# A change to a kernel

A Trainium2 kernel in raw Bass. Each change is traced through the code before it is run; then its result is given, and at the end why.

## The inputs

The reference program's inputs, by name, type and shape:

~~~text
L0_attn_x: float32 [8, 256, 128]
L0_attn_w_kv_down: float32 [128, 128]
L0_attn_w_kv_up: float32 [128, 2048]
L0_attn_w_q: float32 [128, 1024]
L0_attn_w_out: float32 [1024, 128]
L0_ffn_Wqkv: float32 [6, 128, 3072]
L0_ffn_q_scale: float32 [6, 64]
L0_ffn_k_scale: float32 [6, 64]
L0_ffn_Wo: float32 [6, 1024, 128]
L0_ffn_ln_g: float32 [6, 128]
L0_ffn_ln_b: float32 [6, 128]
L0_ffn_W1: float32 [6, 128, 682]
L0_ffn_b1: float32 [6, 682]
L0_ffn_W2: float32 [6, 341, 128]
L0_ffn_b2: float32 [6, 128]
~~~

## The kernel

This version passes the check below. Parts that the changes do not touch are left out, as marked.

~~~python
import itertools
from contextlib import ExitStack
import numpy as np
import concourse.bass as bass
from concourse import mybir
F32 = mybir.dt.float32
BF16 = mybir.dt.bfloat16
F32R = mybir.dt.float32r
ALU = mybir.AluOpType
ACT = mybir.ActivationFunctionType
AX_X = mybir.AxisListType.X
ds = bass.ds
P = 128
NB, T = 8, 256
TT = T // P
DEPTH = 6
H, D = 16, 64
G, HG = 4, 4
HD = H * D
GW = HG * D
STEPS = NB * G
WIN = 32
LN_EXP = "natural_log_exp_and_others"
INNER = P * 4 * 2 // 3
CW = [P, P, INNER - 2 * P]
PAIRS = NB // 2
# ... lines 27 to 34 left out
KEYS = 2 * WIN
TILES = P // WIN
UNITS = DEPTH * NB
# ... lines 38 to 44 stand in the diff
Q1, Q2, K1, K2, LG, LB, B2, BA, BG, NPAR = 0, 1, 2, 3, 4, 5, 6, 7, 10, 13
CONST = {}
_at = 0
for _name, _n in (("ident", P), ("mask_causal", 3 * P), ("mask_local", 4 * KEYS), ("blk", P),
# ... lines 49 to 52 left out
def constants():
    c = np.zeros((P, NCONST), np.float32)
    def put(name, a):
        at, n = CONST[name]
# ... lines 57 to 78 left out
    scale = base[:, None] ** ((pos[None, :] - T // 2) / (WIN // 2)).astype(np.float64)
# ... lines 80 to 83 left out
def build(nc, x, w_kv_down, w_kv_up, w_q, w_out, Wqkv, q_scale, k_scale, Wo, ln_g, ln_b, W1, b1, W2, b2, const, out):
    with ExitStack() as ctx:
        def sb(name, shape, dt=F32):
            return ctx.enter_context(nc.sbuf_tensor(name, shape, dt))
        def sem(name):
            return ctx.enter_context(nc.semaphore(name))
        consts = sb("consts", [P, NCONST])
        def con(name):
            at, n = CONST[name]
            return consts[:, at:at + n]
        ident = con("ident")
# ... lines 95 to 97 left out
        xs = sb("xs", [P, NB, T + 1])
        attn = sb("attn", [P, NB, T])
        xh = sb("xh", [P, NB, T])
# ... lines 101 to 107 left out
        wo = sb("wo", [P, HD // P, P])
        w1 = sb("w1", [P, 2 * INNER])
        w2 = sb("w2", [P, 3, P])
# ... lines 111 to 113 left out
        gain = sb("gain", [P, 2])
        gate_bias = sb("gate_bias", [P, 3])
        out_bias = sb("out_bias", [P, 4])
# ... lines 117 to 127 left out
        x_rows = zqk[:, 0:2, :, :, :].rearrange("p g a b t -> p (g a b t)").rearrange("p (n c) -> p n c", c=P)
        xn_rows = v_sb[:, 0, :, :].rearrange("p a t -> p (a t)").rearrange("p (n c) -> p n c", c=P)
# ... lines 130 to 132 left out
        spread = probs_t.rearrange("p h c -> p (h c)")[:, 0:HG * TILES * KEYS].rearrange("p (h s c) -> p h s c", h=HG, s=TILES)
# ... lines 134 to 137 left out
        yt = sb("yt", [P, HD // P, T])
        xc = sb("xc", [P, T])
        xc2 = sb("xc2", [P, T])
        ln_v = sb("ln_v", [P, T])
        rstd = sb("rstd", [P, T])
        gate = sb("gate", [P, 3, 2 * T])
        hid = sb("hid", [P, 3, 2 * T])
        tiny = sb("tiny", [P, 2])
# ... lines 146 to 149 left out
        pair_bank = ctx.enter_context(nc.psum_tensor("pair_bank", [P, 2, 512], F32))
        bank = [pair_bank[:, 0, :], pair_bank[:, 1, :]] + [ctx.enter_context(nc.psum_tensor(f"bank{i}", [P, 512], F32)) for i in range(2, 8)]
        B_T, B_M, B_X = bank[2], bank[3], bank[6]
        both = pair_bank[:, :, 0:4 * KEYS].rearrange("p a (k r) -> p a k r", r=KEYS)
        B_S, B_Q, B_K, B_Y, B_N = bank[:4], bank[4], bank[5], bank[6], bank[7]
        names = """const_in x_in small_in wkv_down_in wqk_in wv_in wo_in out_dma
# ... lines 156 to 162 stand in the diff
            scores_done top_ready shifted raised sum_ready part_ready weights_ready turned spread_ready lpv_done lyt_ready
            wo_in0 wo_in1 wo_in2 wo_in3 lwo_done lres_done xc_done xc_ready xc_squared var_done ln_var rstd_ready xh_raw xh_ready
            w1_gate_in w1_up_in w2_in gate_done gate_ready gelu_done up_done hid_ready mlp_done mlp_res""".split()
        S = {n: sem(n) for n in names}
        def after(eng, name, value):
            if not (isinstance(value, int) and value <= 0):
                eng.wait_ge(S[name], value)
# ... lines 170 to 181 left out
        def last_batch(step, ph, slot):
            for g in range(G):
                step(ph, NB - 1, ("s2", "post"), g, 1)
                slot(g - G)
# ... lines 186 to 192 stand in the diff
        def mlp_slot(s, first):
            return s % (2 * G) == first % (2 * G) and first <= s < first + 2 * G * MLPS
# ... lines 195 to 200 stand in the diff
            sp.dma_start(consts[:, :], const).then_inc(S["const_in"], 16)
            sp.dma_start(x_rows[:, :, :], x.rearrange("b (t p) c -> p (b t) c", p=P)).then_inc(S["x_in"], 16)
            sp.dma_start(wdown[:, :], w_kv_down).then_inc(S["wkv_down_in"], 16)
            sp.dma_start(wq, w_q).then_inc(S["wqk_in"], 16)
            sp.dma_start(wk, w_kv_up[:, 0:HD]).then_inc(S["wqk_in"], 16)
            sp.dma_start(wv, w_kv_up[:, HD:2 * HD]).then_inc(S["wv_in"], 16)
            sp.dma_start(wo[:, :, :], w_out.rearrange("(c p) n -> p c n", p=P)).then_inc(S["wo_in"], 16)
            def gate_weights(l):
                sp.dma_start(w1[:, INNER:2 * INNER], W1[ds(l, 1), :, INNER:2 * INNER].rearrange("a p n -> (a p) n")).then_inc(S["w1_gate_in"], 16)
# ... lines 210 to 246 left out
            def slot(s):
# ... lines 248 to 276 left out
                if l:
                    sp.wait_ge(S["gate_done"], 3 * PAIRS * l)
                    gate_weights(l)
                l = layer_begun(s, LAYER + 13)
                if l:
                    sp.wait_ge(S["up_done"], 3 * PAIRS * l)
                    up_weights(l)
                l = layer_begun(s, LAYER + 14)
# ... lines 285 to 291 stand in the diff
            for p in range(PAIRS):
                sp.wait_ge(S["rows_ready"], p + 1)
                b0 = 2 * p
                sp.dma_start(out[b0:b0 + 2, :, :].rearrange("b (t p) c -> p (b t) c", p=P),
                             xn_rows[:, TT * b0:TT * b0 + 2 * TT, :]).then_inc(S["out_dma"], 16)
            sp.wait_ge(S["out_dma"], 16 * PAIRS)
        @block.gpsimd
        def _(pool):
            pool.memset(tiny[:, 0:1], 2.0 ** -64).then_inc(S["tiny_ready"], 1)
# ... lines 301 to 307 left out
            def split_weights(src, g, high, count, done):
# ... lines 309 to 311 left out
                pool.tensor_tensor(w_low[:, :, cols], src[:, :, cols], w_high[:, :, cols].bitcast(F32), ALU.subtract).then_inc(S[done], 1)
# ... lines 313 to 315 left out
            def rotated(m, parity, idx, prod, mark):
                pool.wait_ge(S[prod], m + 1)
                after(pool, "zn_ready", m - 1)
                for half in range(2):
                    a = pool.tensor_tensor(z_raw[:, parity, idx, half, :], rot_u[:, idx, half, :], rot_v[:, idx, 1 - half, :], ALU.add)
# ... lines 321 to 326 stand in the diff
                    pool.wait_ge(S["bound_ready"], s + 4)
                    after(pool, f"z_in{(s + 1) % G}", 16 * 2 * HG * ((s + 1) // G + 1))
                    pool.wait_ge(S["k_summed"], s + 4)
                    normalise(s + 3, 1)
                if one:
                    pool.wait_ge(S["k_square"], s + 5)
                    pool.wait_ge(S["q_square"], s + 5)
                    after(pool, "n_done", s + 4)
                    pool.tensor_tensor(sqs[:, :, :], sq[:, :, 0, :], sq[:, :, 1, :], ALU.add).then_inc(S["sums_ready"], 1)
# ... lines 336 to 338 left out
                if one:
                    rotated(s + 4, s % 2, 0, "q_prod", "q_summed")
                for g in range(G):
                    l = layer_begun(s, LAYER - 7 + g)
                    if l:
# ... lines 344 to 352 stand in the diff
                pool.tensor_copy(x_high[:, 0, :], attn[:, i, :]).then_inc(S["cq_high"], 1)
                pool.wait_ge(S["cq_high"], i + 1)
                pool.tensor_tensor(x_low[:, 0, :], attn[:, i, :], x_high[:, 0, :].bitcast(F32), ALU.subtract).then_inc(S["cq_split"], 1)
                pool.wait_ge(S["latent_ready"], i // 2 + 1)
                after(pool, "v_done", G * i)
                pool.tensor_copy(x_high[:, 1, :], xh[:, i, :]).then_inc(S["ck_high"], 1)
                pool.wait_ge(S["ck_high"], i + 1)
                pool.tensor_tensor(x_low[:, 1, :], xh[:, i, :], x_high[:, 1, :].bitcast(F32), ALU.subtract).then_inc(S["ck_split"], 1)
# ... lines 361 to 366 left out
            for i in range(1, NB):
                split_causal(i)
            pool.wait_ge(S["w_in"], 16 * 3)
# ... lines 370 to 376 stand in the diff
            act.preload_act_table_set(LN_EXP)
            flat = xn_rows[:, :, :].rearrange("p a c -> p (a c)")
            act.wait_ge(S["centred"], 1)
            act.activation(xh[:, :, :].rearrange("p a c -> p (a c)"), flat, ACT.Square).then_inc(S["squared"], 1)
            act.wait_ge(S["tiny_ready"], 2)
            act.wait_ge(S["var_sum"], 1)
            act.activation(stats[:, 2, :], stats[:, 1, :], ACT.Ln, bias=tiny[:, 1:2], scale=1.0 / P).then_inc(S["rstd_ln"], 1)
            act.wait_ge(S["rstd_ln"], 1)
            act.activation(stats[:, 3, :], stats[:, 2, :], ACT.Exp, scale=-0.5).then_inc(S["rstd_row"], 1)
# ... lines 386 to 389 left out
            def exps(n, pair):
                for h in (2 * pair, 2 * pair + 1):
                    act.wait_ge(S["nm_ready"], HG * n + h + 1)
                    at = 0
                    for t, (k0, w) in enumerate(SPANS):
                        a = act.activation(probs[:, h, t * P + k0:t * P + k0 + w], B_S[h][:, at:at + w], ACT.Exp,
                                           bias=nm[:, h, t:t + 1], accum_out=rsum[:, h, t:t + 1])
# ... lines 397 to 411 left out
            def causal(ph, b, has, g, odd):
# ... lines 413 to 427 left out
                if late:
                    j, og = i if g else i - 1, (g - 1) % G
# ... lines 430 to 445 left out
            def rotary_scales(l):
                act.activation(par_rot[:, 0:LG], pars[:, 0:LG, ds(l, 1)].rearrange("p n a -> p (n a)"), ACT.Copy)
                act.activation(par_rot[:, LG:LG + 2], pars[:, Q2:LG:2, ds(l, 1)].rearrange("p n a -> p (n a)"), ACT.Copy, scale=-1.0).then_inc(S["rot_par_ready"], 1)
            def rotary_tables(l, idx):
                act.wait_ge(S["rot_par_ready"], l + 1)
                for part, c2 in enumerate((2 * idx + 1, LG + idx)):
                    j = 2 * idx + part
                    for half, c in enumerate((2 * idx, c2)):
                        m = act.activation(tabs[:, j, half, :], con("rot")[:, j * T:(j + 1) * T], ACT.Copy, scale=par_rot[:, c:c + 1])
                m.then_inc(S[("q_tabs_ready", "k_tabs_ready")[idx]], 1)
            def squares(m, done, src, idx, mark):
# ... lines 457 to 462 stand in the diff
                three, four = active(s, 0, GROUPS), active(s, 1, GROUPS + 1)
                normed = g == 0 and active(s, 2 * G, 2 * G + GROUPS)
                if two and s >= 0:
                    values_out(s + 3)
# ... lines 467 to 488 stand in the diff
                if two:
                    m = s + 3
                    act.wait_ge(S["n_done"], m + 1)
                    act.activation(ln_n(m), B_N[:, :].rearrange("p (a t) -> p a t", a=2), ACT.Ln, bias=tiny[:, 0:1], scale=LNS).then_inc(S["ln_done"], 1)
                    act.wait_ge(S["ln_done"], m + 1)
                    after(act, "zn_ready", m)
                    act.activation(rinv(m), ln_n(m), ACT.Exp, scale=-0.5).then_inc(S["rinv_ready"], 1)
# ... lines 496 to 501 left out
                l = layer_begun(s, LAYER - 4)
                if l:
# ... lines 504 to 522 stand in the diff
                        act.wait_ge(S["gate_done"], 3 * p + c + 1)
                        after(act, "hid_ready", 3 * p + c - 2)
# ... lines 525 to 538 stand in the diff
                l = layer_begun(s, LAYER + 10)
                if l:
                    gate_biases(l)
# ... lines 542 to 546 left out
            rotary_tables(0, 1)
            rotary_tables(0, 0)
            middle(act, causal, 0)
# ... lines 550 to 555 stand in the diff
            pe.wait_ge(S["const_in"], 16)
            pe.wait_ge(S["masks_ready"], 3)
            pe.wait_ge(S["xn_ready"], 1)
            for p in range(PAIRS):
# ... lines 560 to 599 left out
            def weigh_values(n, g, pair, odd):
# ... lines 601 to 603 left out
                for h in (2 * pair, 2 * pair + 1):
                    pt_taken(n, h)
                    f = slice(g * GW + h * D, g * GW + (h + 1) * D)
                    rows, at = slice(D * (h % 2), D * (h % 2) + D), T * pair
                    pe.matmul(B_Y[rows, at:at + T], v_sb[:, odd, 0, f], probs_t[:, h, P:3 * P], start=True, stop=True,
                              tile_position=(0, D * (h % 2)), skip_group_check=True)
                    mm = pe.matmul(B_Y[rows, at + P:at + T], v_sb[:, odd, 1, f], probs_t[:, h, 0:P], start=False, stop=True,
# ... lines 611 to 613 left out
            def project_causal(j, bankx, g, src, mark):
                for half in range(2):
                    cols, dst = slice(g * GW + half * P, g * GW + half * P + P), bankx[:, half * T:(half + 1) * T]
                    pe.matmul(dst, w_high[:, j, cols], x_high[:, src, :], start=True, stop=False)
                    pe.matmul(dst, w_low[:, j, cols], x_high[:, src, :], start=False, stop=False)
                    mm = pe.matmul(dst, w_high[:, j, cols], x_low[:, src, :], start=False, stop=True)
                mm.then_inc(S[mark], 1)
            def causal(ph, b, has, g, odd):
                i = b
                s1, s2, post = ("s1" in has), ("s2" in has), ("post" in has)
                last = s2 and not s1
# ... lines 625 to 630 left out
                if post and s2 and g:
                    after(pe, "zq_ready", n1 if s1 else i * G + G)
                if post and s2 and g == 1:
# ... lines 634 to 642 stand in the diff
                    if not s2:
                        pe.wait_ge(S["c_split_done"], g + 1)
                    after(pe, "zk_ready", n1)
# ... lines 646 to 656 left out
                if s1:
# ... lines 658 to 665 left out
                    for t in range(TT):
                        dst, tokens = B_N[:, t * GW:(t + 1) * GW], slice(t * P, (t + 1) * P)
                        pe.matmul(dst, x_high[:, 1, tokens], w_high[:, 2, cols], start=True, stop=False)
                        pe.matmul(dst, x_high[:, 1, tokens], w_low[:, 2, cols], start=False, stop=False)
                        mm = pe.matmul(dst, x_low[:, 1, tokens], w_high[:, 2, cols], start=False, stop=True)
                    mm.then_inc(S["v_done"], 1)
                if last:
                    queries(g)
                if s2:
# ... lines 675 to 680 stand in the diff
                m.then_inc(S["wo_done"], 1)
            def keys(m):
                g, unit = m % G, m // G
                if m == 0:
                    pe.wait_ge(S["zk_ready"], STEPS)
                if g == 0:
                    pe.wait_ge(S["x_split"], unit + 1)
                if m % LAYER < G:
                    pe.wait_ge(S["split_done"], G * (m // LAYER) + g + 1)
                project(m, 1, B_K, g, unit % 2, "lk_done", ("k_prod", "k_square"))
# ... lines 691 to 701 stand in the diff
                pe.wait_ge(S[f"z_in{g}"], 16 * 2 * HG * (unit + 1))
                after(pe, "weights_ready", n)
                for a in range(2):
                    pe.matmul(bank[a][:, 0:4 * KEYS], ident_b[:, :], mask_b["local"][:, :], start=True, stop=True)
                for pair in range(2):
                    for x in range(2):
                        for tile in range(TILES):
                            j = block_of(tile, x)
                            k0, skip = max(WIN * (j - 1), 0), WIN if j == 0 else 0
                            at = (2 * pair + x) * KEYS
                            for a in range(2):
                                rows = slice(D * a, D * a + D)
                                mm = pe.matmul(bank[a][WIN * tile:WIN * tile + WIN, at + skip:at + KEYS], zqk[rows, g, 0, pair, WIN * j:WIN * j + WIN],
# ... lines 715 to 717 left out
            def turn_windows(n):
                pe.wait_ge(S["weights_ready"], n + 1)
                after(pe, "lyt_ready", n)
                for h in range(HG):
                    m = pe.transpose(B_T[:, h * P:(h + 1) * P], scored[:, h % 2, 2 * (h // 2):2 * (h // 2) + 2, :].rearrange("p x r -> p (x r)"), ident)
                m.then_inc(S["turned"], 1)
            def weigh_windows(n, unit, g, odd):
                pe.wait_ge(S["lv_ready"], n + 1)
                pe.wait_ge(S[f"v_late_in{g}"], 32 * (unit + 1))
                pe.wait_ge(S["spread_ready"], n + 1)
                for pair, tile, a in itertools.product(range(2), range(TILES), range(2)):
                    h, t = 2 * pair + a, tile // 2
                    f = slice(g * GW + h * D, g * GW + (h + 1) * D)
                    y = B_T[D * a:D * a + D, T * pair:T * pair + T].rearrange("p (t x s c) -> p t s x c", t=TT, x=2, s=2)
                    mm = pe.matmul(y[:, t, tile % 2, :, :], (v_sb if tile % 2 else v_late)[:, odd, t, f], spread[:, h, tile, :], start=True, stop=True,
                                   tile_position=(0, D * a), skip_group_check=True)
                mm.then_inc(S["lpv_done"], 1)
            def project(m, j, bankx, g, odd, mark, taken):
                for name in taken:
                    after(pe, name, m)
                for half in range(2):
# ... lines 739 to 741 left out
                    mm = pe.matmul(dst, w_high[:, j, cols], x_low[:, odd, :], start=False, stop=True)
                mm.then_inc(S[mark], 1)
            def values(m, g, odd):
# ... lines 745 to 748 left out
                for t in range(TT):
                    dst, tokens = B_N[:, t * GW:(t + 1) * GW], slice(t * P, (t + 1) * P)
                    pe.matmul(dst, x_high[:, odd, tokens], w_high[:, 2, cols], start=True, stop=False)
                    pe.matmul(dst, x_high[:, odd, tokens], w_low[:, 2, cols], start=False, stop=False)
                    mm = pe.matmul(dst, x_low[:, odd, tokens], w_high[:, 2, cols], start=False, stop=True)
                mm.then_inc(S["lv_done"], 1)
            def slot(s):
# ... lines 756 to 758 left out
                if s == 1:
                    pe.wait_ge(S["spread_zero"], 2)
# ... lines 761 to 764 left out
                if one:
                    keys(s + 4)
                if s == 0:
# ... lines 768 to 784 stand in the diff
                    weigh_windows(s - 1, (s - 1) // G, (s - 1) % G, (s - 1) // G % 2)
                for c in range(3):
                    if mlp_slot(s, 13 + c):
                        p = (s - 13 - c) // (2 * G)
                        b = 2 * p % NB
                        if c == 0:
                            pe.wait_ge(S["xh_ready"], 2 * p + 2)
                            after(pe, "mlp_res", p)
                            if p % PAIRS == 0:
                                pe.wait_ge(S["w1_gate_in"], 16 * (p // PAIRS + 1))
# ... lines 795 to 798 left out
                        at = INNER + c * P
# ... lines 800 to 814 left out
                if mlp_slot(s, 20):
# ... lines 816 to 820 left out
                    for c in range(3):
                        mm = pe.matmul(B_M[:, :], w2[0:CW[c], c, :], hid[0:CW[c], c, :], start=(c == 0), stop=(c == 2))
# ... lines 823 to 836 left out
                if g == 3 and active(s, 7, 7 + GROUPS):
# ... lines 838 to 843 left out
                    pe.matmul(B_M[:, 0:T], con("avg"), xc2[:, :], start=True, stop=True).then_inc(S["var_done"], 1)
            first_batch(causal, 0)
            middle(pe, causal, 0)
            for g in range(G):
                causal(0, NB - 1, ("s2", "post"), g, 1)
            turn(causal, 0, ("post",))
# ... lines 850 to 860 stand in the diff
            dve.tensor_copy(ident_b[:, :], ident).then_inc(S["masks_ready"], 1)
            dve.tensor_copy(mask_b["causal"][:, :], con("mask_causal")).then_inc(S["masks_ready"], 1)
            dve.tensor_copy(mask_b["local"][:, :], con("mask_local")).then_inc(S["masks_ready"], 1)
            NT = NB * TT
            dve.wait_ge(S["x_in"], 16)
            dve.tensor_reduce(stats[:, 0, :], x_rows[:, :, :], AX_X, ALU.add).then_inc(S["mean"], 1)
            dve.wait_ge(S["mean"], 1)
            dve.tensor_scalar(stats[:, 1, :], stats[:, 0, :], 1.0 / P, None, ALU.mult).then_inc(S["mean"], 1)
# ... lines 869 to 875 left out
            for p in range(PAIRS):
                dve.wait_ge(S["xnt_done"], p + 1)
                src = bank[p][:, :].rearrange("p (a t) -> p a t", a=2)
# ... lines 879 to 883 left out
            def maxima(n, pair):
                for h in (2 * pair, 2 * pair + 1):
                    dve.wait_ge(S["qk_done"], HG * n + h + 1)
                    at = 0
# ... lines 888 to 907 left out
            def causal(ph, b, has, g, odd):
                i = b
                s1, s2, post = ("s1" in has), ("s2" in has), ("post" in has)
                n, n1 = i * G + g, (i + 1) * G + g
                if s2:
                    maxima(n, 0)
                if late_pair(g, has):
# ... lines 915 to 921 stand in the diff
                    pt_out(n, 0)
                if s1:
# ... lines 924 to 943 left out
            def rotate(m, idx, src, done, taken, mark):
                dve.wait_ge(S[done], m + 1)
                after(dve, taken, m)
                if m % LAYER == 0:
                    dve.wait_ge(S[("q_tabs_ready", "k_tabs_ready")[idx]], m // LAYER + 1)
                src = src[:, :].rearrange("p (a t) -> p a t", a=2)
                dve.tensor_tensor(rot_u[:, idx, :, :], src, tabs[:, 2 * idx, :, :], ALU.mult)
                dve.tensor_tensor(rot_v[:, idx, :, :], src, tabs[:, 2 * idx + 1, :, :], ALU.mult).then_inc(S[mark], 1)
            def split_input(unit, b, odd):
                src = xs[:, b, 0:T]
# ... lines 954 to 959 stand in the diff
            def slot(s):
# ... lines 961 to 986 stand in the diff
                    dve.wait_ge(S["rinv_ready"], s + 4)
                    dve.tensor_scalar(rinv(s + 3), rinv(s + 3), 1e12 / ROOT, None, ALU.min).then_inc(S["bound_ready"], 1)
                if s == 0:
# ... lines 990 to 1001 stand in the diff
                    after(dve, "mlp_res", (s + 8 - LAYER) // (2 * G) + 1)
                    split_input(unit, (s + 8) // G % NB, (s + 8) // G % 2)
# ... lines 1004 to 1014 stand in the diff
                if l:
                    out_biases(l)
            dve.wait_ge(S["latent_ready"], PAIRS)
# ... lines 1018 to 1020 left out
            middle(dve, causal, 0)
            dve.wait_ge(S["v_done"], STEPS)
            split_input(0, 0, 0)
# ... lines 1024 to 1039 stand in the diff
def kernel(**inputs):
    import concourse.bacc as bacc
    from concourse.bass_utils import run_bass_kernel_spmd
# ... lines 1043 to 1056 left out
~~~

## The check

Each version is built for the chip and then run in the instruction-level simulator with its race detector on. The run must end, and the outputs must be finite and agree with the reference within bounds. A version can fail by a data race, a semaphore race, a deadlock, NaN or inf, wrong values, a read of memory that it has not written, or a refusal by the build. The simulator fills memory that was never written with NaN and refuses most reads of bytes that still belong to an earlier tile.

## Change 1, to the kernel above

~~~diff
--- before.py
+++ after.py
@@ -38,7 +38,7 @@
 GROUPS = UNITS * G
 LAYER = NB * G
 MLPS = UNITS // 2
-FIRST, LAST = -4, GROUPS + 14
+FIRST = -4
 def block_of(slot, x):
     return 4 * (slot // 2) + slot % 2 + 2 * x
 PT_ON_DVE, PT_ON_ACT = (1, 3), (0, 2)
@@ -156,7 +156,7 @@
             tiny_ready zeros_ready masks_ready mean centred squared var_sum rstd_ln rstd_row xn_ready xnt_done xt_ready xs_ready
             pars_turned pars_ready c_split_high c_split_done cq_high cq_split ck_high ck_split down_done latent_ready
             q_done k_done zq_ready zk_ready v_done v_ready qk_done nm_ready exp_done rrec_ready pn_ready pt_done pt_dve pt_act pv_done
-            yt_ready wo_done res_done fin_sum fin_done rows_ready""".split()
+            yt_ready wo_done res_done fin_sum fin_done rows_ready rest_sum""".split()
         names += """spread_zero w_in split_high split_done rot_par_ready q_tabs_ready k_tabs_ready gain_ready gate_bias_ready out_bias_ready
             x_high_ready x_split lk_done lq_done lv_done k_prod q_prod k_square q_square sums_ready k_summed q_summed
             n_done ln_done rinv_ready bound_ready zn_ready z_in0 z_in1 z_in2 z_in3 lv_ready v_late_in0 v_late_in1 v_late_in2 v_late_in3
@@ -186,7 +186,7 @@
         def turn(step, ph, has):
             step(ph, NB, has, 0, 0)
         def stream(slot):
-            for s in range(LAST):
+            for s in range(GROUPS):
                 slot(s)
         def active(s, first, last):
             return first <= s < last
@@ -195,6 +195,8 @@
         def layer_begun(s, at):
             l, k = divmod(s - at, LAYER)
             return l + 1 if k == 0 and 0 <= l < DEPTH - 1 else 0
+        W, N, L = UNITS - 1, GROUPS - 1, MLPS - 1
+        UP_BANKS, GATE_BANKS, ROW_BANKS = (0, 1, 4), (3, 2, 5), (5, 7, 7, 0)
         block = ctx.enter_context(nc.Block())
         @block.sync
         def _(sp):
@@ -285,7 +287,7 @@
                 if l:
                     sp.wait_ge(S["mlp_done"], PAIRS * l)
                     down_weights(l)
-            for s in range(FIRST, LAST):
+            for s in range(FIRST, GROUPS):
                 slot(s)
             sp.wait_ge(S["scores_done"], GROUPS)
             sp.dma_start(x_rows[:, :, :], x.rearrange("b (t p) c -> p (b t) c", p=P)).then_inc(S["x_in"], 16)
@@ -321,6 +323,9 @@
                 a.then_inc(S[mark], 1)
             def slot(s):
                 one, two = active(s, -4, GROUPS - 4), active(s, -3, GROUPS - 3)
+                if s == 0:
+                    pool.wait_ge(S["pv_done"], STEPS)
+                    pool.memset(spread[:, :, :, :], 0.0).then_inc(S["spread_zero"], 1)
                 if one:
                     rotated(s + 4, s % 2, 1, "k_prod", "k_summed")
                 if two:
@@ -344,9 +349,6 @@
                         pool.wait_ge(S["w_in"], 16 * 3 * (l + 1))
                         pool.wait_ge(S["lv_done"], s + 4)
                         split_weights(w_qkv, g, "split_high", G * l + g + 1, "split_done")
-                if s == 0:
-                    pool.wait_ge(S["pv_done"], STEPS)
-                    pool.memset(spread[:, :, :, :], 0.0).then_inc(S["spread_zero"], 1)
             def split_causal(i):
                 pool.wait_ge(S["xt_ready"], i // 2 + 1)
                 after(pool, "q_done", G * i)
@@ -370,7 +372,7 @@
             for g in range(G):
                 pool.wait_ge(S["v_done"], STEPS - G + g + 1)
                 split_weights(w_qkv, g, "split_high", g + 1, "split_done")
-            for s in range(FIRST, LAST):
+            for s in range(FIRST, GROUPS):
                 slot(s)
         @block.scalar
         def _(act):
@@ -457,6 +459,38 @@
                 act.wait_ge(S[done], m + 1)
                 after(act, "sums_ready", m)
                 act.activation(sq[:, idx, :, :], src[:, :].rearrange("p (a t) -> p a t", a=2), ACT.Square).then_inc(S[mark], 1)
+            def spread_out(n):
+                act.wait_ge(S["turned"], n + 1)
+                after(act, "lpv_done", n)
+                tiles = B_T.rearrange("p (h s c) -> p h s c", h=HG, s=TILES)
+                for x in range(2):
+                    rows = slice(KEYS * x, KEYS * x + KEYS)
+                    a = act.activation(spread[rows, :, :, WIN * x:WIN * x + WIN], tiles[rows, :, :, :], ACT.Copy)
+                a.then_inc(S["spread_ready"], 1)
+            def deviations(w, src):
+                act.wait_ge(S["var_done"], w + 1)
+                act.activation(ln_v[:, :], src[:, 0:T], ACT.Ln, bias=tiny[:, 1:2]).then_inc(S["ln_var"], 1)
+                act.wait_ge(S["ln_var"], w + 1)
+                after(act, "xh_raw", w)
+                act.activation(rstd[:, :], ln_v[:, :], ACT.Exp, scale=-0.5).then_inc(S["rstd_ready"], 1)
+            def gained(w):
+                act.wait_ge(S["xh_raw"], w + 1)
+                act.activation(xh[:, w % NB, :], xc[:, :], ACT.Identity, bias=gain[:, 1:2], scale=gain[:, 0:1]).then_inc(S["xh_ready"], 1)
+            def xc_squares(w):
+                act.wait_ge(S["xc_ready"], w + 1)
+                after(act, "var_done", w)
+                act.activation(xc2[:, :], xc[:, :], ACT.Square).then_inc(S["xc_squared"], 1)
+            def output_out(n):
+                og = n % G
+                act.wait_ge(S["lpv_done"], n + 1)
+                after(act, "lwo_done", n + 1 - G)
+                act.activation(yt[:, 2 * og:2 * og + 2, :], B_T.rearrange("p (c t) -> p c t", c=2), ACT.Copy).then_inc(S["lyt_ready"], 1)
+            def gelus(p):
+                act.preload_act_table(ACT.Gelu)
+                act.wait_ge(S["gate_ready"], 3 * p + 3)
+                act.activation(gate[:, 0:2, :], gate[:, 0:2, :], ACT.Gelu).then_inc(S["gelu_done"], 1)
+            def last_gelus(p):
+                act.activation(gate[0:CW[2], 2, :], gate[0:CW[2], 2, :], ACT.Gelu).then_inc(S["gelu_done"], 1)
             def slot(s):
                 g = s % G
                 one, two = active(s, -4, GROUPS - 4), active(s, -3, GROUPS - 3)
@@ -467,22 +501,11 @@
                 if s == 1:
                     act.wait_ge(S["spread_zero"], 2)
                 if four:
-                    act.wait_ge(S["turned"], s)
-                    after(act, "lpv_done", s - 1)
-                    tiles = B_T.rearrange("p (h s c) -> p h s c", h=HG, s=TILES)
-                    for x in range(2):
-                        rows = slice(KEYS * x, KEYS * x + KEYS)
-                        a = act.activation(spread[rows, :, :, WIN * x:WIN * x + WIN], tiles[rows, :, :, :], ACT.Copy)
-                    a.then_inc(S["spread_ready"], 1)
+                    spread_out(s - 1)
                 if mlp_slot(s, 17):
                     act.preload_act_table_set(LN_EXP)
                 if normed:
-                    w = (s - 8) // G
-                    act.wait_ge(S["var_done"], w + 1)
-                    act.activation(ln_v[:, :], B_M[:, 0:T], ACT.Ln, bias=tiny[:, 1:2]).then_inc(S["ln_var"], 1)
-                    act.wait_ge(S["ln_var"], w + 1)
-                    after(act, "xh_raw", w)
-                    act.activation(rstd[:, :], ln_v[:, :], ACT.Exp, scale=-0.5).then_inc(S["rstd_ready"], 1)
+                    deviations((s - 8) // G, B_M)
                 if three:
                     act.wait_ge(S["shifted"], s + 1)
                     act.activation(both, both, ACT.Exp).then_inc(S["raised"], 1)
@@ -504,19 +527,11 @@
                     act.wait_ge(S["q_prod"], LAYER * l)
                     rotary_tables(l, 0)
                 if g == 3 and active(s, 7, 7 + GROUPS):
-                    w = (s - 7) // G
-                    act.wait_ge(S["xc_ready"], w + 1)
-                    after(act, "var_done", w)
-                    act.activation(xc2[:, :], xc[:, :], ACT.Square).then_inc(S["xc_squared"], 1)
+                    xc_squares((s - 7) // G)
                 if normed:
-                    w, b = (s - 8) // G, (s - 8) // G % NB
-                    act.wait_ge(S["xh_raw"], w + 1)
-                    act.activation(xh[:, b, :], xc[:, :], ACT.Identity, bias=gain[:, 1:2], scale=gain[:, 0:1]).then_inc(S["xh_ready"], 1)
+                    gained((s - 8) // G)
                 if four:
-                    og = (s - 1) % G
-                    act.wait_ge(S["lpv_done"], s)
-                    after(act, "lwo_done", s - G)
-                    act.activation(yt[:, 2 * og:2 * og + 2, :], B_T.rearrange("p (c t) -> p c t", c=2), ACT.Copy).then_inc(S["lyt_ready"], 1)
+                    output_out(s - 1)
                 for c in range(3):
                     if mlp_slot(s, 13 + c):
                         p = (s - 13 - c) // (2 * G)
@@ -525,14 +540,11 @@
                         act.activation(gate[0:CW[c], c, :], B_M[0:CW[c], :], ACT.Identity, bias=gate_bias[0:CW[c], c:c + 1]).then_inc(S["gate_ready"], 1)
                 session = mlp_slot(s, 16)
                 if session:
-                    p = (s - 16) // (2 * G)
-                    act.preload_act_table(ACT.Gelu)
-                    act.wait_ge(S["gate_ready"], 3 * p + 3)
-                    act.activation(gate[:, 0:2, :], gate[:, 0:2, :], ACT.Gelu).then_inc(S["gelu_done"], 1)
+                    gelus((s - 16) // (2 * G))
                 if one:
                     squares(s + 4, "lq_done", B_Q, 0, "q_square")
                 if session:
-                    act.activation(gate[0:CW[2], 2, :], gate[0:CW[2], 2, :], ACT.Gelu).then_inc(S["gelu_done"], 1)
+                    last_gelus((s - 16) // (2 * G))
                 l = layer_begun(s, LAYER + 6)
                 if l:
                     gains(l)
@@ -550,6 +562,21 @@
             last_batch(causal, 0, slot)
             turn(causal, 0, ("post",))
             stream(slot)
+            spread_out(N)
+            deviations(W - 1, B_M)
+            output_out(N)
+            gained(W - 1)
+            gelus(L - 1)
+            last_gelus(L - 1)
+            act.preload_act_table_set(LN_EXP)
+            xc_squares(W)
+            deviations(W, bank[2])
+            gained(W)
+            act.preload_act_table(ACT.Gelu)
+            for c in range(3):
+                act.wait_ge(S["gate_done"], 3 * L + c + 1)
+                act.wait_ge(S["hid_ready"], 3 * L - 3 + c + 1)
+                act.activation(gate[0:CW[c], c, :], bank[GATE_BANKS[c]][0:CW[c], :], ACT.Gelu, bias=gate_bias[0:CW[c], c:c + 1]).then_inc(S["gelu_done"], 1)
         @block.tensor
         def _(pe):
             pe.sem_inc(S["wo_done"], 1)
@@ -634,9 +661,8 @@
                     pe.wait_ge(S["wo_in"], 16)
                     pe.wait_ge(S["yt_ready"], G * i)
                     if last:
-                        pe.wait_ge(S["q_square"], 1)
-                        pe.wait_ge(S["q_prod"], 1)
-                    project_out(B_Q)
+                        pe.wait_ge(S["lv_ready"], 1)
+                    project_out(B_N if last else B_Q)
                 if s1:
                     if g == 0:
                         pe.wait_ge(S["ck_split"], i + 2)
@@ -675,6 +701,18 @@
                     weigh_values(n, g, 0, odd)
                 if last:
                     values(g, g, 0)
+            def project_group(n):
+                og, unit = n % G, n // G
+                pe.wait_ge(S["lyt_ready"], n + 1)
+                if n % LAYER < G:
+                    pe.wait_ge(S[f"wo_in{og}"], 16 * (n // LAYER + 1))
+                if og == 0:
+                    after(pe, "lres_done", unit)
+                if n == 0:
+                    pe.wait_ge(S["res_done"], NB)
+                for c in (2 * og, 2 * og + 1):
+                    mm = pe.matmul(B_X[:, 0:T], wo[:, c, :], yt[:, c, :], start=(c == 0), stop=(c == HD // P - 1))
+                mm.then_inc(S["lwo_done"], 1)
             def project_out(bankx):
                 for c in range(HD // P):
                     m = pe.matmul(bankx[:, 0:T], wo[:, c, :], yt[:, c, :], start=(c == 0), stop=(c == HD // P - 1))
@@ -691,11 +729,11 @@
             def queries(m):
                 if m == 0:
                     pe.wait_ge(S["zq_ready"], STEPS)
-                if m == 1:
-                    pe.wait_ge(S["res_done"], NB - 1)
                 project(m, 0, B_Q, m % G, m // G % 2, "lq_done", ("q_prod", "q_square"))
             def norms(m):
                 pe.wait_ge(S["lv_ready"], m + 1)
+                if m == 0:
+                    pe.wait_ge(S["res_done"], NB - 1)
                 pe.wait_ge(S["sums_ready"], m + 1)
                 pe.matmul(B_N[:, :], con("blk"), sqs[:, :, :].rearrange("p a t -> p (a t)"), start=True, stop=True).then_inc(S["n_done"], 1)
             def windows(n, unit, g):
@@ -768,17 +806,7 @@
                     pe.wait_ge(S["yt_ready"], STEPS)
                     project_out(B_Y)
                 if active(s, 2, GROUPS + 2):
-                    n, og, unit = s - 2, (s - 2) % G, (s - 2) // G
-                    pe.wait_ge(S["lyt_ready"], n + 1)
-                    if (s - 2) % LAYER < G:
-                        pe.wait_ge(S[f"wo_in{og}"], 16 * ((s - 2) // LAYER + 1))
-                    if og == 0:
-                        after(pe, "lres_done", unit)
-                    if n == 0:
-                        pe.wait_ge(S["res_done"], NB)
-                    for c in (2 * og, 2 * og + 1):
-                        mm = pe.matmul(B_X[:, 0:T], wo[:, c, :], yt[:, c, :], start=(c == 0), stop=(c == HD // P - 1))
-                    mm.then_inc(S["lwo_done"], 1)
+                    project_group(s - 2)
                 if two:
                     norms(s + 3)
                 if four:
@@ -850,11 +878,52 @@
             for h in range(HG):
                 pt_taken(STEPS - 1, h)
             stream(slot)
-            for p in range(PAIRS):
+            def rows(p):
                 pe.wait_ge(S["fin_sum"], p + 1)
                 for k in range(2 * TT):
-                    m = pe.transpose(bank[p][:, k * P:(k + 1) * P], xh[:, 2 * p + k // 2, (k % 2) * P:(k % 2 + 1) * P], ident)
+                    m = pe.transpose(bank[ROW_BANKS[p]][:, k * P:(k + 1) * P], xh[:, 2 * p + k // 2, (k % 2) * P:(k % 2 + 1) * P], ident)
                 m.then_inc(S["fin_done"], 1)
+            def hidden(p, c, at, bankx, mark):
+                b = 2 * p % NB
+                pe.matmul(bankx[0:CW[c], :], w1[:, at + c * P:at + c * P + CW[c]], xh[:, b:b + 2, :].rearrange("p a t -> p (a t)"),
+                          start=True, stop=True).then_inc(S[mark], 1)
+            turn_windows(N)
+            project_group(N - 1)
+            weigh_windows(N, W, G - 1, W % 2)
+            pe.wait_ge(S["q_prod"], GROUPS)
+            pe.wait_ge(S["q_square"], GROUPS)
+            for c in range(3):
+                hidden(L - 1, c, 0, bank[UP_BANKS[c]], "up_done")
+            pe.wait_ge(S["k_prod"], GROUPS)
+            pe.wait_ge(S["k_square"], GROUPS)
+            rows(0)
+            project_group(N)
+            pe.wait_ge(S["lres_done"], UNITS)
+            pe.wait_ge(S["ln_var"], W)
+            pe.matmul(bank[3][:, 0:T], con("center"), xs[:, NB - 1, 0:T], start=True, stop=True).then_inc(S["xc_done"], 1)
+            pe.wait_ge(S["xc_squared"], UNITS)
+            pe.matmul(bank[2][:, 0:T], con("avg"), xc2[:, :], start=True, stop=True).then_inc(S["var_done"], 1)
+            for c in range(3):
+                pe.wait_ge(S["hid_ready"], 3 * L - 3 + c + 1)
+                mm = pe.matmul(bank[6][:, :], w2[0:CW[c], c, :], hid[0:CW[c], c, :], start=(c == 0), stop=(c == 2))
+            mm.then_inc(S["mlp_done"], 1)
+            pe.wait_ge(S["ln_done"], GROUPS)
+            rows(1)
+            pe.wait_ge(S["xh_ready"], UNITS)
+            pe.wait_ge(S["ln_var"], UNITS)
+            pe.wait_ge(S["rows_ready"], 1)
+            for c in range(3):
+                hidden(L, c, INNER, bank[GATE_BANKS[c]], "gate_done")
+            for c in range(3):
+                hidden(L, c, 0, bank[UP_BANKS[c]], "up_done")
+            pe.wait_ge(S["rows_ready"], 2)
+            rows(2)
+            pe.wait_ge(S["mlp_res"], L)
+            for c in range(3):
+                pe.wait_ge(S["hid_ready"], 3 * L + c + 1)
+                mm = pe.matmul(bank[6][:, :], w2[0:CW[c], c, :], hid[0:CW[c], c, :], start=(c == 0), stop=(c == 2))
+            mm.then_inc(S["mlp_done"], 1)
+            rows(3)
         @block.vector
         def _(dve):
             dve.wait_ge(S["const_in"], 16)
@@ -915,7 +984,7 @@
                     pt_out(n - 1, 1)
                 if post and s2 and g == 1:
                     dve.wait_ge(S["wo_done"], i + 1)
-                    dve.tensor_copy(attn[:, ds(b - 1, 1), :].rearrange("p a t -> p (a t)"), B_Q[:, 0:T]).then_inc(S["res_done"], 1)
+                    dve.tensor_copy(attn[:, ds(b - 1, 1), :].rearrange("p a t -> p (a t)"), (B_Q if s1 else B_N)[:, 0:T]).then_inc(S["res_done"], 1)
                 if s2:
                     probabilities(n, 0)
                     maxima(n, 1)
@@ -954,6 +1023,41 @@
                 dve.tensor_copy(x_high[:, odd, :], src).then_inc(S["x_high_ready"], 1)
                 dve.wait_ge(S["x_high_ready"], unit + 1)
                 dve.tensor_tensor(x_low[:, odd, :], src, x_high[:, odd, :].bitcast(F32), ALU.subtract).then_inc(S["x_split"], 1)
+            def mlp_residual(p, bankx):
+                b = 2 * p % NB
+                dve.wait_ge(S["mlp_done"], p + 1)
+                for rows, at in ((slice(0, 64), 0), (slice(64, P), 1)):
+                    dst = xs[rows, b:b + 2, at:at + T]
+                    a = dve.scalar_tensor_tensor(out=dst, in0=bankx[rows, :].rearrange("p (a t) -> p a t", a=2), scalar=out_bias[rows, 0:1], in1=dst, op0=ALU.add, op1=ALU.add)
+                a.then_inc(S["mlp_res"], 1)
+            def centred_out(w):
+                dve.wait_ge(S["xc_done"], w + 1)
+                after(dve, "xh_ready", w)
+                dve.tensor_copy(xc[:, :], B_M[:, 0:T]).then_inc(S["xc_ready"], 1)
+            def normed_out(w):
+                dve.wait_ge(S["rstd_ready"], w + 1)
+                dve.tensor_tensor(xc[:, :], xc[:, :], rstd[:, :], ALU.mult).then_inc(S["xh_raw"], 1)
+            def residual(w):
+                b = w % NB
+                dve.wait_ge(S["lwo_done"], G * (w + 1))
+                for rows, at in ((slice(0, 64), 0), (slice(64, P), 1)):
+                    dst = xs[rows, b, at:at + T]
+                    a = dve.tensor_tensor(dst, B_X[rows, 0:T], dst, ALU.add)
+                a.then_inc(S["lres_done"], 1)
+            def hidden_out(p, c, bankx, gelus):
+                dve.wait_ge(S["up_done"], 3 * p + c + 1)
+                dve.wait_ge(S["gelu_done"], gelus)
+                after(dve, "mlp_done", p)
+                dve.scalar_tensor_tensor(out=hid[0:CW[c], c, :], in0=bankx[0:CW[c], :], scalar=out_bias[0:CW[c], 1 + c:2 + c],
+                                         in1=gate[0:CW[c], c, :], op0=ALU.add, op1=ALU.mult).then_inc(S["hid_ready"], 1)
+            def whole(p):
+                for rows, at in ((slice(0, 64), 0), (slice(64, P), 1)):
+                    a = dve.tensor_tensor(xh[rows, 2 * p:2 * p + 2, :], xs[rows, 2 * p:2 * p + 2, at:at + T], attn[rows, 2 * p:2 * p + 2, :], ALU.add)
+                a.then_inc(S["fin_sum"], 1)
+            def rows_out(p):
+                dve.wait_ge(S["fin_done"], p + 1)
+                tiles = slice(2 * TT * p, 2 * TT * (p + 1))
+                dve.tensor_tensor(xn_rows[:, tiles, :], bank[ROW_BANKS[p]][:, :].rearrange("p (k c) -> p k c", c=P), x_rows[:, tiles, :], ALU.add).then_inc(S["rows_ready"], 1)
             def out_biases(l):
                 dve.tensor_copy(out_bias[:, :], pars[:, B2:B2 + 4, ds(l, 1)].rearrange("p n a -> p (n a)")).then_inc(S["out_bias_ready"], 1)
                 dve.wait_ge(S["out_bias_ready"], l + 1)
@@ -961,26 +1065,15 @@
                 g = s % G
                 one, two, three = active(s, -4, GROUPS - 4), active(s, -3, GROUPS - 3), active(s, 0, GROUPS)
                 if mlp_slot(s, 21):
-                    p = (s - 21) // (2 * G)
-                    b = 2 * p % NB
-                    dve.wait_ge(S["mlp_done"], p + 1)
-                    for rows, at in ((slice(0, 64), 0), (slice(64, P), 1)):
-                        dst = xs[rows, b:b + 2, at:at + T]
-                        a = dve.scalar_tensor_tensor(out=dst, in0=B_M[rows, :].rearrange("p (a t) -> p a t", a=2), scalar=out_bias[rows, 0:1], in1=dst, op0=ALU.add, op1=ALU.add)
-                    a.then_inc(S["mlp_res"], 1)
+                    mlp_residual((s - 21) // (2 * G), B_M)
                 if g == 3 and active(s, 7, 7 + GROUPS):
-                    w = (s - 7) // G
-                    dve.wait_ge(S["xc_done"], w + 1)
-                    after(dve, "xh_ready", w)
-                    dve.tensor_copy(xc[:, :], B_M[:, 0:T]).then_inc(S["xc_ready"], 1)
+                    centred_out((s - 7) // G)
                 if three:
                     shift_windows(s)
                 if one:
                     rotate(s + 4, 1, B_K, "lk_done", "k_summed", "k_prod")
                 if g == 0 and active(s, 8, 8 + GROUPS):
-                    w = (s - 8) // G
-                    dve.wait_ge(S["rstd_ready"], w + 1)
-                    dve.tensor_tensor(xc[:, :], xc[:, :], rstd[:, :], ALU.mult).then_inc(S["xh_raw"], 1)
+                    normed_out((s - 8) // G)
                 if three:
                     weigh_down(s)
                 if two:
@@ -990,12 +1083,7 @@
                     dve.wait_ge(S["wo_done"], NB + 1)
                     dve.tensor_copy(attn[:, NB - 1, :], B_Y[:, 0:T]).then_inc(S["res_done"], 1)
                 if g == 1 and active(s, 5, 5 + GROUPS):
-                    w, b = (s - 5) // G, (s - 5) // G % NB
-                    dve.wait_ge(S["lwo_done"], G * (w + 1))
-                    for rows, at in ((slice(0, 64), 0), (slice(64, P), 1)):
-                        dst = xs[rows, b, at:at + T]
-                        a = dve.tensor_tensor(dst, B_X[rows, 0:T], dst, ALU.add)
-                    a.then_inc(S["lres_done"], 1)
+                    residual((s - 5) // G)
                 if g == 0 and active(s, -4, GROUPS - 8):
                     unit = (s + 8) // G
                     after(dve, "lv_done", G * (unit - 1))
@@ -1004,11 +1092,7 @@
                 for c in range(3):
                     if mlp_slot(s, 17 + c):
                         p = (s - 17 - c) // (2 * G)
-                        dve.wait_ge(S["up_done"], 3 * p + c + 1)
-                        dve.wait_ge(S["gelu_done"], 2 * p + (2 if c == 2 else 1))
-                        after(dve, "mlp_done", p)
-                        dve.scalar_tensor_tensor(out=hid[0:CW[c], c, :], in0=B_M[0:CW[c], :], scalar=out_bias[0:CW[c], 1 + c:2 + c],
-                                                 in1=gate[0:CW[c], c, :], op0=ALU.add, op1=ALU.mult).then_inc(S["hid_ready"], 1)
+                        hidden_out(p, c, B_M, 2 * p + (2 if c == 2 else 1))
                 if one:
                     rotate(s + 4, 0, B_Q, "q_square", "q_summed", "q_prod")
                 l = layer_begun(s, LAYER + 15)
@@ -1024,16 +1108,32 @@
             last_batch(causal, 0, slot)
             turn(causal, 0, ("post",))
             stream(slot)
-            dve.wait_ge(S["mlp_res"], MLPS)
+            whole(0)
+            whole(1)
+            normed_out(W - 1)
+            residual(W)
+            centred_out(W)
+            for c in range(3):
+                hidden_out(L - 1, c, bank[UP_BANKS[c]], 2 * L - 2 + (2 if c == 2 else 1))
             dve.wait_ge(S["x_in"], 32)
-            for p in range(PAIRS):
-                for rows, at in ((slice(0, 64), 0), (slice(64, P), 1)):
-                    a = dve.tensor_tensor(xh[rows, 2 * p:2 * p + 2, :], xs[rows, 2 * p:2 * p + 2, at:at + T], attn[rows, 2 * p:2 * p + 2, :], ALU.add)
-                a.then_inc(S["fin_sum"], 1)
-            for p in range(PAIRS):
-                dve.wait_ge(S["fin_done"], p + 1)
-                tiles = slice(2 * TT * p, 2 * TT * (p + 1))
-                dve.tensor_tensor(xn_rows[:, tiles, :], bank[p][:, :].rearrange("p (k c) -> p k c", c=P), x_rows[:, tiles, :], ALU.add).then_inc(S["rows_ready"], 1)
+            rows_out(0)
+            normed_out(W)
+            mlp_residual(L - 1, bank[6])
+            last = slice(NB - 2, NB)
+            for rows, at in ((slice(0, 64), 0), (slice(64, P), 1)):
+                a = dve.tensor_tensor(attn[rows, last, :], xs[rows, last, at:at + T], attn[rows, last, :], ALU.add)
+            a.then_inc(S["rest_sum"], 1)
+            rows_out(1)
+            hidden_out(L, 0, bank[UP_BANKS[0]], 2 * L + 1)
+            whole(2)
+            for c in (1, 2):
+                hidden_out(L, c, bank[UP_BANKS[c]], 2 * L + c + 1)
+            rows_out(2)
+            dve.wait_ge(S["mlp_done"], MLPS)
+            dve.wait_ge(S["rest_sum"], 1)
+            dve.scalar_tensor_tensor(out=xh[:, last, :], in0=bank[6][:, :].rearrange("p (a t) -> p a t", a=2), scalar=out_bias[:, 0:1],
+                                     in1=attn[:, last, :], op0=ALU.add, op1=ALU.add).then_inc(S["fin_sum"], 1)
+            rows_out(3)
 _INS = ["L0_attn_x", "L0_attn_w_kv_down", "L0_attn_w_kv_up", "L0_attn_w_q", "L0_attn_w_out", "L0_ffn_Wqkv",
         "L0_ffn_q_scale", "L0_ffn_k_scale", "L0_ffn_Wo", "L0_ffn_ln_g", "L0_ffn_ln_b", "L0_ffn_W1", "L0_ffn_b1",
         "L0_ffn_W2", "L0_ffn_b2"]
~~~

### Trace

1. The diff, hunk by hunk.
- `LAST` is dropped; the loops of `stream`, sync and gpsimd end at `GROUPS`. New semaphore `rest_sum`.
- New constants: W=47, N=191, L=23, `UP_BANKS`, `GATE_BANKS`, `ROW_BANKS`.
- Pool slot 0: the `spread` memset moves to the front.
- Act: blocks become helpers; the tail is straight-line, with Gelu read directly from PSUM.
- PE: the last causal `project_out` uses `B_N` (bank 7) and waits on `lv_ready`; the `res_done` wait moves from `queries(1)` to `norms(0)`; new tail.
- DVE: the residual copy reads `B_N` when `s1` is false; helpers; new tail with `whole`, the `attn` partial sum and `rows_out`.

2. Which trips are lost? GROUPS=192, so slots 192..205 go. At Act s=192: `spread_out(191)`, `deviations(46)`, `gained(46)`, `output_out(191)`, gelu p=22. At 195/196: unit 47. At 197..199: gate p=23. DVE: residual 47 at 193, hidden p=22 at 193..195, residual of MLP 22 at 197. Every one reappears. `layer_begun(s, LAYER+14)` last fires at 32+14+128=174, so no printed weight load is lost. The sync and PE lines left out cannot be checked.

3. Is the causal bank change safe? At g=0 `values(0,0,0)` fills `B_N`; at g=1 the wait `lv_ready` 1 precedes `project_out(B_N)`. Then `values(1,1,0)` overwrites `B_N` ahead of `norms(0)`, so the moved `res_done` wait does not guard it. What does? `weigh_values(n, g, 0, odd)` precedes it and calls `pt_taken(n, h)`. Those probabilities come from `probabilities(n, 0)`, which DVE issues after the copy to `attn`. That orders the read before the overwrite. Where Act calls `values_out(0)` for s<0 is left out, so that liveness stays open.

4. Does the earlier Pool wait block? It needs `pv_done` STEPS, which PE reaches in `turn(causal, 0, ("post",))`, before PE slot 0. `norms(2)` in slot -1 needs `sums_ready` 3, given by Pool slot -2. No printed cycle results.

5. PE tail, first half. `turn_windows(191)` waits `weights_ready` 192, which frees banks 0 and 1; q waits at 192 free bank 4. Up p=22 reads xh[4:6] into 0, 1, 4. `k_prod`/`k_square` 192 free bank 5 for `rows(0)`. `project_group(191)` waits `lyt_ready` 192, which also ends Act's last read of bank 2. The center matmul waits `lres_done` 48 and `ln_var` 47, the last read of bank 3 by unit 46. The avg matmul to bank 2 waits `xc_squared` 48. The down matmul for p=22 goes to bank 6, freed by `lres_done` 48, and waits `hid_ready` 67, 68, 69.

6. PE tail, second half. `ln_done` 192 frees bank 7 for `rows(1)`. Gate p=23 uses banks 3, 2, 5: `xh_ready` 48 covers bank 3, `ln_var` 48 bank 2, `rows_ready` 1 bank 5. Up reuses 0, 1, 4 after `hid_ready` 69. `rows(2)` reuses bank 7 after `rows_ready` 2. The last down waits `mlp_res` 23, and `rows(3)` takes bank 0 after `hid_ready` 70. No bank conflict is found.

7. Counts on Act. After `last_gelus(22)`, `gelu_done` is 2*23=46. The three final Gelus raise it to 47, 48, 49. DVE asks 2L+1=47, then 2L+c+1 = 48 and 49. For p=22 it asks 45, 45, 46. All agree. Overwriting `gate` waits `hid_ready` 67, 68, 69. Table sets: LN_EXP before unit 47, Gelu loaded again before the last three.

8. Can the tail hang? DVE order: normed 46, residual 47, centred 47, hidden 22, rows 0, normed 47, MLP residual 22. PE gives `lwo_done` 192 after `rows(0)`, whose `fin_sum` 1 comes from `whole(0)` at the head of the DVE tail. Act reaches `xc_squares(47)` after gelus 22, whose inputs it made itself by s=191. DVE's `rows_out(1)` needs `rows(1)`, which needs no later DVE result. PE's `rows_ready` 2 comes before `whole(2)` on DVE, and `fin_sum` 3 follows without a PE result beyond up 70 and Gelu 47. No cycle.

9. DVE reading what DVE wrote. The Trainium skill's VectorE page states that the DRAIN does not make a same-engine read-after-write safe. The old tail began with `dve.wait_ge(S["mlp_res"], MLPS)`, which is removed. `whole(1)` reads xs[2:4], written by MLP residual p=21 (`mlp_res` 22). PE waited `mlp_res` 22 at gate p=22, slot 189, and DVE later waited `xc_done` 47, issued by PE after that. Ordered. `whole(0)` follows likewise.

10. The `attn` partial sum reads xs[7] after `residual(47)`. `rstd_ready` 48 follows `var_done` 48, `xc_squared` 48, and the center matmul that waited `lres_done` 48. Ordered.

11. `whole(2)` reads xs[4:6]. `mlp_residual(22, bank[6])` writes them and raises `mlp_res` to 23. What stands between on DVE? The two `attn` adds wait on nothing. `rows_out(1)` waits `fin_done` 2: `rows(1)` needs only `ln_done` and `fin_sum` 2, set earlier. `hidden_out(23, 0)` waits `up_done` 70, `gelu_done` 47, `mlp_done` 23. The up matmul waited `xh_ready` 48, `ln_var` 48 and `rows_ready` 1; `rows_ready` 1 and `xh_raw` 48 are issued by DVE before this residual. Gelu 47 needs `gate_done` 70 and `hid_ready` 67, also earlier DVE work.

12. Does any chain return `mlp_res` 23, `rest_sum`, `rows_ready` 2 or `hid_ready` 70 to DVE before `whole(2)`? PE waits `rows_ready` 2 only after all three up matmuls, and `mlp_res` 23 later still. `dve.wait_ge(S["rest_sum"], 1)` stands near the end. So no wait orders the write of xs[4:6] with its read in `whole(2)`. The four intervening DVE operations give distance; the skill page says one intervening operation removed stale data in its measurement, but that is not a semaphore edge. The printed code puts self-waits on such pairs (`mean`, `x_high_ready`).

13. The remaining final write: xh[6:8] from bank 6 and `attn`, one PSUM input, after `mlp_done` 24, which follows the last read of xh[6:8]. The x reload waits `scores_done` 192; `v_sb[:, 0]` is free since unit 47 is odd. Both close.

14. Weighing: banks, counts and liveness close on the printed lines except the place of `values_out(0)`. The one unordered pair is DVE's write of xs[4:6] in `mlp_residual(22)` against the read in `whole(2)`, present on every schedule. Values would probably still be right, so the forecast is a data race reported by the detector, with doubt over whether in-order DVE work at that distance is accepted.

Verdict before the run: it fails with a data race (chance of passing: 42 in 100).

### Result

The version failed with a data race.

~~~text
RaceCondition: Single-core race (core 0)
READ(xs) without proper synchronization with prior op WRITE(xs) which is DVE instruction #3034, but this READ is only synchronized with DVE instructions through #3033.
Prior Instruction I-37618 : DVE TensorScalarPtr wait:S[mlp_done]>=23 out=[dt.float32@xs_set+1028:[[2056, 64], [257, 2], [1, 256]]] in=[dt.float32@bank6_set:[[512, 64], [1, 512]], dt.float32@out_bias_set:[[4, 64], [1, 1]], dt.float32@xs_set+1028:[[2056, 64], [257, 2], [1, 256]]] op0=AluOpType.add reverse0=False op1=AluOpType.add reverse1=False apply_transpose=False is_tensor_scalar_addr=False is_scalar_tensor_tensor=True is_tensor_tensor_scan=False negate_second_output=False 
Current Instruction I-37628 : DVE TensorTensor out=[dt.float32@xh_set+1024:[[2048, 64], [1, 512]]] in=[dt.float32@xs_set+1028:[[2056, 64], [257, 2], [1, 256]], dt.float32@attn_set+1024:[[2048, 64], [1, 512]]] op=AluOpType.add 
~~~

## Trying a fix

Step 12 found it. I-37618, DVE instruction #3034, is the first half of `mlp_residual(L - 1, bank[6])`; I-37628 is `whole(2)`. Offset 1028 is 4 * 257, batch 4 of `xs`. The read needs `mlp_res` at 23, which is `L`.

~~~diff
--- before.py
+++ after.py
@@ -1126,4 +1126,5 @@
             rows_out(1)
             hidden_out(L, 0, bank[UP_BANKS[0]], 2 * L + 1)
+            dve.wait_ge(S["mlp_res"], L)
             whole(2)
             for c in (1, 2):
~~~

The slots raise `mlp_res` 22 times and the tail's residual once, so the wait for 23 needs that residual and nothing later. The increment sits on its second half, behind the first half on DVE. No cycle can arise, because the producer is earlier in the same queue. The other tail reads of `xs` are ordered by steps 9 and 10. A second fault in `rows_out(2)`, the last sum or a left-out line could still show. Chance of passing: 86 in 100.

The patched version passed the check.

The run confirms that the added wait orders `whole(2)` behind the residual: the race is gone, nothing it hid appeared, and the build, values and liveness pass; the patched version was not run on a chip. The patch cures the fault. Its wait asks for an increment already issued on DVE and takes back no line of the change. The try's sentence that steps 9 and 10 order the other tail reads of `xs` goes too far: those steps do not take up the reads inside `residual(47)` and `mlp_residual(22)`; the run found no race there.

## Why change 1 failed

The deciding rule is that, for the race detector, issue order on VectorE alone does not count as order between a write and a later read: a wait that leads back to the write, or an explicit drain between the two, is needed. It comes from the message and agrees with the Trainium skill's VectorE page. In the passing kernel `dve.wait_ge(S["mlp_res"], MLPS)` stood before all the final sums; the change dropped it.

On a chip, that page's measurement says one intervening DVE op removes stale data. Here the second residual half, two `attn` adds, `rows_out(1)` and `hidden_out(L, 0, ...)` lie between. Its hold model also makes the `attn` add starting at partition 0 wait for the half starting at 64. Likely only the checker objects; not run on a chip.

The trace in hindsight. The forecast was right. Steps 11 and 12 decided it: they followed each wait between the residual and `whole(2)` and found none that leads back to the residual's write.

Step 4 is false in one place: the PE calls `slot` only through `stream(slot)`, which starts at 0, so it has no slot -1, and the calls of `norms(0)` to `norms(2)` must stand in left-out lines. Step 3's order of `values(1, 1, 0)` ahead of `norms(0)`, and with it the claim that the moved `res_done` wait does not guard `B_N`, is therefore not shown and is doubtful, since `norms(0)` writes the same `B_N` and waits there for `lv_ready` 1, not 2. Neither bears on the failure.

The result settles the doubt in step 14 whether in-order DVE work at that distance is accepted: it is not. Step 10 holds: the center matmul waits `lres_done` 48 and DVE waits its `xc_done` 48. Step 3 rests on left-out lines for `pt_taken` and the place of `values_out(0)`, and step 9 on the left-out place of the PE's `xc_done` 47 matmul in its slot; step 2 left the omitted sync and PE lines open. The patched version passed with all of these as they were.

To carry over. When a tail is reordered and one wide semaphore wait is removed, list each same-engine write and later read it covered, and find for each pair a wait whose chain starts at or after that write, or an explicit drain between the two; in-order issue on VectorE with other operations between did not satisfy this race detector.
